# A change to a kernel

A Trainium2 kernel in raw Bass. Each change is traced through the code before it is run; then its result is given, and at the end why.

## The inputs

From the reference program:

~~~python
kernel_name = 'mk_gnn_resnorm_d4_gnn_r32_5a0b48'
~~~

The reference program's inputs, by name, type and shape:

~~~text
x: float32 [3125, 64]
src: int32 [53125]
dst: int32 [53125]
edge_attr_64: float32 [53125, 64]
edge_weight: float32 [53125]
edge_weight_n2: float32 [53125]
L0_gnn_W1: float32 [64, 256]
L0_gnn_a1_src: float32 [8, 32]
L0_gnn_a1_dst: float32 [8, 32]
L0_gnn_b1: float32 [256]
L0_gnn_W2: float32 [256, 64]
L0_gnn_a2_src: float32 [1, 64]
L0_gnn_a2_dst: float32 [1, 64]
L0_gnn_b2: float32 [64]
L1_gnn_Wn: float32 [64, 64]
L1_gnn_bn: float32 [64]
L1_gnn_We1: float32 [64, 64]
L1_gnn_be1: float32 [64]
L1_gnn_We2: float32 [64, 64]
L1_gnn_be2: float32 [64]
L1_gnn_Wc: float32 [64, 64]
L1_gnn_bc: float32 [64]
L1_gnn_Wp: float32 [64, 64]
L1_gnn_bp: float32 [64]
L2_gnn_l1_wq: float32 [64, 128]
L2_gnn_l1_bq: float32 [128]
L2_gnn_l1_wk: float32 [64, 128]
L2_gnn_l1_bk: float32 [128]
L2_gnn_l1_wv: float32 [64, 128]
L2_gnn_l1_bv: float32 [128]
L2_gnn_l1_ws: float32 [64, 64]
L2_gnn_l1_bs: float32 [64]
L2_gnn_l2_wq: float32 [64, 128]
L2_gnn_l2_bq: float32 [128]
L2_gnn_l2_wk: float32 [64, 128]
L2_gnn_l2_bk: float32 [128]
L2_gnn_l2_wv: float32 [64, 128]
L2_gnn_l2_bv: float32 [128]
L2_gnn_l2_ws: float32 [64, 64]
L2_gnn_l2_bs: float32 [64]
L3_gnn_W_low: float32 [64, 64]
L3_gnn_W_high: float32 [64, 64]
L3_gnn_W_mlp: float32 [64, 64]
L3_gnn_av_low: float32 [64, 1]
L3_gnn_av_high: float32 [64, 1]
L3_gnn_av_mlp: float32 [64, 1]
L3_gnn_att_vec: float32 [3, 3]
~~~

## The kernel

This version passes the check below. Parts that the changes do not touch are left out, as marked.

~~~python
from contextlib import ExitStack
import concourse.bass as bass
from concourse import mybir
P = 128
N, D, E = 3125, 64, 53125
KN = -(-N // P)
NPAD = KN * P
T = -(-E // P)
T += -T % 8
EPAD = T * P
G = 8
RING = 4
STEPS = T + KN - 1
S = STEPS + -STEPS % (G * RING)
NG = S // G
REAL = -(-STEPS // G)
HEAD_CHUNKS = [(lo, min(lo + 4, REAL)) for lo in range(0, REAL, 4)]
CHUNKS = [(0, 15), (15, 29), (29, 40), (40, 47), (47, 52), (52, REAL)]
C = 4
TP, SP = T // C, S // C
X1 = D + 1
U = X1 + 1
PER_BANK = 512 // U
HEADS, HID = 8, 32
BIG = 1e30
LOG2 = 0.6931471805599453
EPS = 1e-5
# ... lines 28 to 33 left out
AX = mybir.AxisListType.X
class Signal:
    def __init__(self, handle):
        self.sem, self.base = handle, 0
def build(nc, a, out):
    with ExitStack() as ctx:
        def sb(name, shape, dt=F32):
            return ctx.enter_context(nc.sbuf_tensor(name, shape, dt))
        def sem(name):
            return ctx.enter_context(nc.semaphore(name))
        ps = ctx.enter_context(nc.psum_tensor("ps", [P, 8, 512], F32))
        xs = sb("xs", [P, KN, X1])
        x_all = sb("x_all", [P, S * X1])
        arena = sb("arena", [P, 12800])
        score = sb("score", [P, S * HEADS])
        dsel = sb("dsel", [P, S])
        src_i = sb("src_i", [P, S], I32)
        step_i = sb("step_i", [2, S], I32)[0:1, :]
# ... lines 52 to 57 stand in the diff
        work = sb("work", [P, 6 * 512])
        oh_s, msg = work[:, 0:2 * 512], work[:, 2 * 512:6 * 512]
        wbuf = sb("wbuf", [P, 456])
        small = sb("small", [P, 6 * KN])
        def view(t, at, *shape):
            n = 1
            for k in shape:
                n *= k
            v = t[:, at:at + n]
            if len(shape) == 2:
                v = v.rearrange("p (a b) -> p a b", b=shape[1])
            if len(shape) == 3:
                v = v.rearrange("p (a b c) -> p a b c", b=shape[1], c=shape[2])
            return v
        xa = view(x_all, 0, S, X1)
        loaded = Signal(sem("loaded"))
        stored = Signal(sem("stored"))
        chain = Signal(sem("vector_chain"))
        to_act = Signal(sem("vector_for_scalar"))
        from_act = Signal(sem("scalar_for_vector"))
        to_pe = Signal(sem("vector_for_tensor"))
        from_pe = Signal(sem("tensor_for_vector"))
        pool_done = Signal(sem("pool_done"))
        turned = Signal(sem("turned"))
# ... lines 82 to 87 stand in the diff
            def __getitem__(self, ins):
                chain.base += 1
                ins.then_inc(chain.sem, 1)
                self.eng.wait_ge(chain.sem, chain.base)
        def hand(eng, signal):
            signal.base += 1
            eng.nop().then_inc(signal.sem, 1)
        def load(pairs):
            with nc.Block() as block:
                @block.sync
                def _(sp):
                    for dst, src in pairs:
                        sp.dma_start(dst, src).then_inc(loaded.sem, 16)
                        loaded.base += 16
                    sp.wait_ge(loaded.sem, loaded.base)
        def store(pairs):
            with nc.Block() as block:
                @block.sync
                def _(sp):
                    for dst, src in pairs:
                        sp.dma_start(dst, src).then_inc(stored.sem, 16)
                        stored.base += 16
                    sp.wait_ge(stored.sem, stored.base)
        def dense(sources, weights, dest):
            tensor, scalar, vector = dense_programs(sources, weights, dest)
            with nc.Block() as block:
                @block.tensor
                def _(pe):
                    tensor(pe)
                @block.scalar
                def _(act):
                    scalar(act)
# ... lines 120 to 129 stand in the diff
            def tensor(pe):
                def turn(n):
                    i, nj = blocks[n]
                    if n >= 2:
                        pe.wait_ge(turned_sb.sem, s0 + n - 1)
                    for m in range(M):
                        for j in range(nj):
                            last = nc.tensor.transpose(ps[0:K[m], 3 * (n % 2) + m, j * P:(j + 1) * P],
                                                       sources[m][:, i + j, :], ident[:, :])
                    last.then_inc(turned.sem, 1)
                def multiply(n):
                    i, nj = blocks[n]
                    pe.wait_ge(turned_sb.sem, s0 + n + 1)
                    if n >= 1:
                        pe.wait_ge(taken.sem, k0 + n)
# ... lines 145 to 150 left out
                    last.then_inc(product.sem, 1)
# ... lines 152 to 156 left out
            def scalar(act):
                for n, (i, nj) in enumerate(blocks):
                    act.wait_ge(turned.sem, t0 + n + 1)
                    if n >= 2:
                        act.wait_ge(product.sem, p0 + n - 1)
                    for m in range(M):
                        last = nc.scalar.copy(xT[0:K[m], n % 2, m, 0:nj * P],
                                              ps[0:K[m], 3 * (n % 2) + m, 0:nj * P])
                    last.then_inc(turned_sb.sem, 1)
            def vector(dve):
                for n, (i, nj) in enumerate(blocks):
                    dve.wait_ge(product.sem, p0 + n + 1)
# ... lines 169 to 175 stand in the diff
            product.base += len(blocks)
            taken.base += len(blocks)
            return tensor, scalar, vector
        def on_vector(steps, scalar=()):
            with nc.Block() as block:
                count = [0, 0]
                a0, r0 = to_act.base, from_act.base
                @block.vector
                def _(dve):
                    v = Vector(dve)
                    def ask():
                        count[0] += 1
                        dve.nop().then_inc(to_act.sem, 1)
                        dve.wait_ge(from_act.sem, r0 + count[0])
                    steps(v, ask)
                if scalar:
                    @block.scalar
                    def _(act):
                        for n, run in enumerate(scalar):
                            act.wait_ge(to_act.sem, a0 + n + 1)
                            run().then_inc(from_act.sem, 1)
                to_act.base += len(scalar)
                from_act.base += len(scalar)
        V = nc.vector
        def split(v, x, parts, by_column=False):
            width = x.shape[2]
# ... lines 202 to 206 left out
        def bc(ap, *shape):
            return ap.to_broadcast([ap.shape[0], *shape])
        def layernorm(y, scratch, dest):
            mean, var = small[:, 0:KN], small[:, KN:2 * KN]
            std, inv = small[:, 2 * KN:3 * KN], small[:, 3 * KN:4 * KN]
            def steps(v, ask):
# ... lines 213 to 263 left out
        def take_sums(dest, narrow=False):
# ... lines 265 to 273 left out
        def aggregate(weight, table):
            W = 2 * D
            acc = view(arena, 3584, KN, W)
            at = 3584 + KN * W
            oh, messages = view(arena, at, 2 * G, P), view(arena, at + 2 * G * P, 2 * G, W)
            ready, done = sem_take("messages_ready"), sem_take("batch_multiplied")
            onehot_ready = sem_take("onehots_ready")
            gathered = [sem_take("gathered") for _ in range(RING)]
            with nc.Block() as block:
                pool_gathers(block, table, gathered)
                @block.tensor
                def _(pe):
                    frame_sums(True)
                    for g in range(REAL):
                        blocks = load_steps(step_i, mybir.EngineType.PE, g * G, G)
                        pe.wait_ge(onehot_ready, g + 1)
                        pe.wait_ge(ready, g + 1)
# ... lines 291 to 295 left out
                def _(act):
                    for g in range(REAL):
# ... lines 298 to 300 left out
                        for j in range(G):
                            for h in range(2):
                                last = nc.scalar.activation(messages[:, g % 2 * G + j, h * D:(h + 1) * D], xa[:, g * G + j, 0:D], ACT.Copy,
                                                            scale=weight[:, g * G + j, h:h + 1])
                        last.then_inc(ready, 1)
                @block.vector
                def _(dve):
                    for g in range(REAL):
                        half = slice(g % 2 * G, (g % 2 + 1) * G)
                        if g >= 2:
                            dve.wait_ge(done, g - 1)
                        compare_steps(oh[:, half, :], g * G).then_inc(onehot_ready, 1)
# ... lines 313 to 320 stand in the diff
            RW = X1 if dot else W
            two = H < 8
            Q = 1 if two else 4
            HS = H // Q
            held = 40 if dot else REAL if two else 12
            xr = view(x_all, 0, held * G, RW)
# ... lines 327 to 331 left out
            sum_of = [halves[:, k % (2 if two else 1), :].rearrange("p (k w) -> p k w", w=W) for k in range(2)]
# ... lines 333 to 342 left out
            if dot:
                messages, prod = view(work, 0, 2, G, W), view(x_all, sums_at + 2 * KN * W, G, W)
# ... lines 345 to 348 left out
            rows = view(score, at, 3, S)[0:HS]
# ... lines 350 to 382 left out
            messages_ready, done, summed = sem_take("messages_ready"), sem_take("step_multiplied"), sem_take("step_summed")
            weights_in = sem_take("weights_taken")
# ... lines 385 to 390 left out
            def order():
# ... lines 392 to 422 left out
                    if g + 1 in ends:
                        yield "bend", ends.index(g + 1)
                        parts += [(ends.index(g + 1), k) for k in range(4)]
# ... lines 426 to 431 stand in the diff
                    for g in range(REAL):
                        if g >= 8:
                            pool.wait_ge(gathered[g % 8], 16 * G * (g // 8))
                        if g >= held:
                            pool.wait_ge(done, G * (g - held + 1))
# ... lines 437 to 443 left out
                def _(sp):
                    def load_T(g):
                        what = onehotT_dram[g] if dot else dst_dram[g * G:(g + 1) * G, :].rearrange("s e -> (s e)").partition_broadcast(P)
                        sp.dma_start(ohT[:, g % SLOTS, :], what).then_inc(ohT_in[g % SLOTS], 16)
                    def load_one(g):
                        sp.dma_start(oh[:, g % 2, :], onehot_dram[g]).then_inc(oh_in[g % 2], 16)
                    def load_flags(c):
                        lo, n = chunks[c][0] * G, (chunks[c][1] - chunks[c][0]) * G
                        for q in range(Q):
                            here = slice(q * n, (q + 1) * n)
                            for k, at in enumerate((flag_f, flag_b)):
                                sp.dma_start(at[here], flags_dram[k, lo:lo + n, :].unsqueeze(1).to_broadcast([n, HS, P])).then_inc(flags_in, 16)
                            for k, at in enumerate((in_first, in_last)):
                                sp.dma_start(at[here], flags_dram[k + 2, lo:lo + n, :]).then_inc(flags_in, 16)
                    for g in range(SLOTS):
                        load_T(g)
                    sp.dma_start(rows.rearrange("p n s -> p (n s)"), rows_dram[0:HS, :]).then_inc(rows_in, 16)
# ... lines 461 to 465 left out
                    for what, n in order():
# ... lines 467 to 480 left out
                        if what == "sums" and dot and n[0] + 2 < REAL:
                            sp.wait_ge(done, (n[0] + 1) * G)
                            load_one(n[0] + 2)
                        if what == "softmax" and n[1] == 3 and n[0] + 1 < len(chunks):
                            sp.wait_ge(flags_used, n[0] + 1)
# ... lines 486 to 491 stand in the diff
                        for k in range(2):
                            sp.wait_ge(oh_kept[k], 16 * len(range(k, REAL, 2)))
                @block.tensor
                def _(pe):
# ... lines 496 to 515 left out
                    def softmax(c, k):
                        lo, hi = chunks[c][0] * G, chunks[c][1] * G
# ... lines 518 to 553 left out
                    def sums(s):
# ... lines 555 to 558 left out
                        if s in starts and s:
                            pe.wait_ge(weights_in, starts.index(s) + 1)
# ... lines 561 to 563 left out
                        if two:
                            pe.wait_ge(messages_ready, s + 1)
                        for j in range(G):
                            n = s * G + j
                            if not two:
                                pe.wait_ge(messages_ready, n + 1)
                            if n >= BANKS:
                                pe.wait_ge(summed, n + 2 - BANKS)
                            row = messages[:, s % 2, j, :] if dot else xr[:, n % (held * G), :]
# ... lines 573 to 577 left out
                    if first is not None:
                        first[0](pe)
                        pe.wait_ge(parted, 1)
                    for what, n in order():
                        if what == "scores":
                            scores(n)
                        if what == "softmax":
# ... lines 585 to 590 stand in the diff
                        act.wait_ge(ohT_in[g % SLOTS], 16 * (g // SLOTS + 1))
                        nc.scalar.activation(ohT[:, g % SLOTS, :], ohT[:, g % SLOTS, :], ACT.Abs, bias=minus_lane[:, :]).then_inc(measured, 1)
                        act.wait_ge(measured, count_measured())
                        nc.scalar.activation(ohT[:, g % SLOTS, :], ohT[:, g % SLOTS, :], ACT.Relu, bias=1.0, scale=-1.0).then_inc(ohT_made, 1)
# ... lines 595 to 598 left out
                    def onehots(s):
                        if s >= 2:
                            act.wait_ge(done, (s - 1) * G)
                        for j in range(G):
                            last = nc.scalar.activation(oh[:, s % 2, j * P:(j + 1) * P], lane[:, :], ACT.Abs,
                                                        bias=dsel[:, s * G + j:s * G + j + 1], scale=-1.0)
                        last.then_inc(measured, 1)
                        act.wait_ge(measured, count_measured())
                        nc.scalar.activation(oh[:, s % 2, :], oh[:, s % 2, :], ACT.Relu, bias=1.0, scale=-1.0).then_inc(oh_made, 1)
                    def both_heads(s):
                        c = [k for k, (lo, hi) in enumerate(chunks) if lo <= s < hi][0]
                        act.wait_ge(weights_in, c + 1)
                        if s >= 2:
                            act.wait_ge(done, (s - 1) * G)
                        for j in range(G):
                            n = s * G + j
                            for h in range(2):
# ... lines 616 to 621 stand in the diff
                            act.wait_ge(scores_out, c + 1)
                            nc.scalar.copy(scT[0:m].rearrange("p h e -> p (h e)"), ps[0:m, SOFT, 0:HS * P]).then_inc(scores_in, 1)
                        if k == 3:
# ... lines 625 to 629 left out
                    if first is not None:
                        first[1](act)
                    for what, n in order():
                        if what == "scores" and not dot:
# ... lines 634 to 647 stand in the diff
                    def here(g):
                        return xr[:, g % held * G:(g % held + 1) * G, :]
                    def scores(g):
                        dve.wait_ge(given, g + 1)
                        dve.wait_ge(gathered[g % 8], 16 * G * (g // 8 + 1))
                        if not dot:
                            at = here(g)[:, :, F:F + H]
# ... lines 655 to 668 left out
                    def reduce(g):
                        dve.wait_ge(multiplied, g + 1)
                        V.tensor_reduce(sc[:, g * G:(g + 1) * G, :].rearrange("p g h -> p (g h)"),
                                        prod.rearrange("p g (h x) -> p (g h) x", h=H), AX, ALU.add).then_inc(scored, 1)
                    def softmax(c, k):
                        lo, hi = chunks[c][0] * G, chunks[c][1] * G
# ... lines 675 to 721 left out
                        if k == 3:
# ... lines 723 to 735 left out
                            V.tensor_tensor(scT[0:m], scT[0:m], bwd[0:m], ALU.subtract).then_inc(centred, 1)
                            if not dot:
                                V.tensor_tensor(fwd[0:m], bwd[0:m], is_last[0:m].unsqueeze(1).to_broadcast([m, HS, P]), ALU.mult).then_inc(top_ready, 1)
                            dve.nop().then_inc(flags_used, 1)
                        if k == 4:
# ... lines 741 to 751 left out
                            dve.nop().then_inc(weights_in, 1)
                    def onehots(s):
                        if s >= 2:
                            dve.wait_ge(done, (s - 1) * G)
                            if keep:
                                dve.wait_ge(oh_kept[s % 2], 16 * (s // 2))
                        compare_steps(oh[:, s % 2, :].rearrange("p (j e) -> p j e", j=G), s * G).then_inc(oh_made, 1)
# ... lines 759 to 769 stand in the diff
                        V.tensor_tensor(at, at, row[:, F:F + H].unsqueeze(2).to_broadcast([P, H, hid]), ALU.mult).then_inc(messages_ready, 1)
                    scaled = [0]
                    def scale_up_to(n, last):
                        while not two and scaled[0] <= min(n, last):
                            scale_step(scaled[0])
                            scaled[0] += 1
                    def sums(s, ahead, blocks):
# ... lines 777 to 793 left out
                        for j in range(G):
# ... lines 795 to 798 left out
                            at = sum_of[n % 2][:, bass.ds(blocks[j], 1), :].rearrange("p a w -> p (a w)")
                            V.tensor_tensor(at, at, ps[:, STEP_BANK + n % BANKS, 0:W], ALU.add).then_inc(summed, 1)
                            if j == 3 and ahead is not None:
# ... lines 802 to 808 stand in the diff
                        beside.vector(dve)
                    V.memset(factors, 1.0)
                    V.memset(halves, 0.0).then_inc(summed, 1)
                    if dot:
                        v[V.memset(xr[:, :, D:X1], 1.0)]
                    blocks = load_steps(step_i, mybir.EngineType.DVE, 0, G)
                    for what, n in order():
# ... lines 816 to 821 left out
                        if what == "softmax":
                            softmax(n[0], n[1] + 1)
                        if what == "messages":
                            messages_of(n)
                        if what == "sums":
                            sums(*n, blocks)
                            if n[0] + 1 < REAL:
# ... lines 829 to 834 stand in the diff
            F = row.shape[2]
            none, tot = view(work_at, 0, KN, H), view(work_at, KN * H, KN, H)
            pair = view(work_at, 2 * KN * H, 2, KN, H)
            sums, den, top = acc[:, :, 0:F], acc[:, :, F:F + H], acc[:, :, F + H:F + 2 * H]
# ... lines 839 to 844 stand in the diff
                v[V.tensor_tensor(tot, top, own, ALU.max)]
                v[V.tensor_tensor(pair[:, 0], top, tot, ALU.subtract)]
                v[V.tensor_tensor(pair[:, 1], own, tot, ALU.subtract)]
                ask()
# ... lines 849 to 858 left out
        def order_edges(raw_i, next_i, raw_f, rows, ea_sorted, raw_sorted):
            NB = -(-NPAD // 512)
# ... lines 861 to 865 left out
            idx_i, spare, none, spare_2 = (view(x_all, at + 3 + n, 1).bitcast(I32) for n in range(4))
            places = view(x_all, at + 4 * P + 2 * T, 4 * T).bitcast(I32)
            spare_f = view(x_all, at + 8, 1)
            row, features = view(x_all, at + P, D + 4), view(x_all, at + 2 * P, P)[0:D]
# ... lines 870 to 874 left out
                def _(pool):
                    pool.iota(node_no, [[1, NPAD]], base=0, channel_multiplier=0, allow_small_or_imprecise_dtypes=True)
                    pool.iota(before, [[-1, P]], base=0, channel_multiplier=1, allow_small_or_imprecise_dtypes=True)
                @block.tensor
                def _(pe):
                    pe.wait_ge(flagged, 1)
                    nc.tensor.matmul(ps[:, 0, 0:1], ones, base, start=True, stop=True).then_inc(count_in, 1)
# ... lines 882 to 901 left out
                def _(sp):
                    with if_unsorted(sp):
                        sp.dma_start(ew_in, a["ew"]).then_inc(ea_in, 16)
                        with sp.Fori(0, T) as t:
                            sp.wait_ge(tile_done, t + 1)
                            sp.dma_start(features, a["ea"][bass.ds(t, 1), :, :].rearrange("a d e -> (a d) e")).then_inc(ea_in, 16)
# ... lines 908 to 1012 left out
                def _(pe):
                    with if_unsorted(pe):
                        with pe.Fori(0, T) as t:
                            pe.wait_ge(row_in, t * 16 + 16)
                            nc.tensor.matmul(ps[:, 1, 0:P], ident[:, :], ident[:, :], start=True, stop=True)
                            nc.tensor.transpose(ps[0:D, 0, 0:P], row[:, 0:D], ident[:, :]).then_inc(turned_out, 1)
                @block.vector
                def _(dve):
                    with if_unsorted(dve):
                        with dve.Fori(0, T) as t:
                            dve.wait_ge(turned_out, t + 1)
                            V.tensor_copy(features, ps[0:D, 0, 0:P]).then_inc(features_ready, 1)
                        dve.wait_ge(row_in, 16 * T + 16)
                        V.tensor_copy(raw_f.rearrange("p b t -> p t b"), raw_sorted[:, :, 0:2])
# ... lines 1027 to 1032 left out
        F = HEADS * HID
# ... lines 1034 to 1037 left out
        fill_ready, weights_in = sem_take("fill_ready"), sem_take("first_weights_in")
# ... lines 1039 to 1065 left out
            def _(dve):
                v = Vector(dve)
                V.memset(next_i, NPAD).then_inc(fill_ready, 1)
                V.memset(zeros, 0.0)
                V.memset(xs[:, :, D:X1], 1.0)
                dve.wait_ge(weights_in, 48)
                v[V.tensor_tensor(t1, att1, W1[:, 0:F].unsqueeze(1).to_broadcast([D, 2, F]), ALU.mult)]
                V.tensor_reduce(W1[:, F:F + 2 * HEADS], t1.rearrange("p a (h c) -> p (a h) c", c=HID), AX, ALU.add)
        pool_done.base += 1
        flags_dram = nc.dram_tensor("flags", (4, S, P), F32).ap()
        dst_dram = nc.dram_tensor("dst_in_block", (S, P), BF16).ap()
        rows_dram = nc.dram_tensor("rows", (HEADS, 3 * S), F32).ap()
        tiles_dram = nc.dram_tensor("tiles", (1, S), I32).ap()
        ew_dram = nc.dram_tensor("ew_by_step", (P, S, 2), F32).ap()
        table0 = nc.dram_tensor("table0", (NPAD, HEADS * HID + HEADS), F32).ap()
# ... lines 1081 to 1097 left out
        rows = view(x_all, 9700, 3, S)[0:HEADS]
# ... lines 1099 to 1107 left out
        batches = [(i, min(4, KN - i)) for i in range(0, KN, 4)]
# ... lines 1109 to 1212 left out
                def turn(n):
                    i, nj = batches[n]
                    if n >= 2:
                        pe.wait_ge(nodes_in, n - 1)
                    for j in range(nj):
                        last = nc.tensor.transpose(ps[0:D, 4 + n % 2, j * P:(j + 1) * P], xs[:, i + j, 0:D], ident[:, :])
                    last.then_inc(nodes_turned, 1)
# ... lines 1220 to 1282 left out
            def vector(dve):
                dve.wait_ge(ew_turned, 1)
                V.tensor_copy(ewT.rearrange("p (b c) e -> p b (c e)", b=2), ps[0:TP, 0:2, :]).then_inc(ewT_in, 1)
                dve.wait_ge(ew_out, 1)
                V.tensor_copy(ew_step.rearrange("p s h -> p h s"), ps[:, 2:4, 0:S]).then_inc(ew_taken, 1)
            @staticmethod
            def sync(sp):
                sp.wait_ge(ew_taken, 1)
                sp.dma_start(ew_dram, ew_step).then_inc(stored.sem, 16)
                stored.base += 16
                sp.wait_ge(stored.sem, stored.base)
        def table(name, width):
            return nc.dram_tensor(name, (NPAD, width), F32).ap()
        def rows_of(t):
            return t.rearrange("(k p) d -> p k d", p=P)
        xw = xs[:, :, 0:D]
        node = [view(x_all, n * KN * D, KN, D) for n in range(8)]
        wide_x = view(x_all, 8 * KN * D, KN, 4 * D)
        onehot_dram = nc.dram_tensor("onehots", (REAL, P, G * P), F32).ap()
        onehotT_dram = nc.dram_tensor("onehots_turned", (REAL, P, G * P), BF16).ap()
        acc = attend(table0, HEADS, tab0, HID, HEAD_CHUNKS, beside=EdgeWeights)
# ... lines 1304 to 1316 left out
        def steps(v, ask):
            for n in range(2):
                v[V.tensor_tensor(t2[:, n, :].rearrange("p (m c) -> p m c", m=2), W2a[:, :, 0:D],
                                  att2[:, n:n + 1, :].to_broadcast([P, 2, D]), ALU.mult)]
                v[V.tensor_reduce(W2a[:, :, D + n], t2[:, n, :].rearrange("p (m c) -> p m c", m=2), AX, ALU.add)]
        on_vector(steps)
        neg = view(x_all, 0, KN, 256)
        def steps(v, ask):
            v[V.tensor_tensor(h1, h1, b1.unsqueeze(1).to_broadcast([P, KN, 256]), ALU.add)]
            v[V.tensor_scalar(neg, h1, 0.0, None, ALU.min)]
            ask()
            v[V.tensor_scalar(h1, h1, 0.0, -1.0, ALU.max, ALU.add)]
            v[V.tensor_tensor(h1, h1, neg, ALU.add)]
# ... lines 1330 to 1335 left out
        def steps(v, ask):
            v[V.tensor_copy(row1, h2[:, :, 0:X1])]
            v[V.tensor_copy(b2_keep, b2)]
            v[V.tensor_tensor(own1, h2[:, :, D:X1], h2[:, :, X1:X1 + 1], ALU.add)]
            v[V.scalar_tensor_tensor(out=own1, in0=own1, scalar=0.2, in1=own1, op0=ALU.mult, op1=ALU.max)]
            split(v, h2[:, :, X1:X1 + 1], tab1, by_column=True)
# ... lines 1342 to 1344 left out
        acc = attend(table1, 1, tab1, D, CHUNKS, keep=True)
# ... lines 1346 to 1350 left out
        def steps(v, ask):
            v[V.tensor_tensor(y, y, b2_keep.unsqueeze(1).to_broadcast([P, KN, D]), ALU.add)]
            v[V.tensor_tensor(y, y, xw, ALU.add)]
# ... lines 1354 to 1360 left out
        def steps(v, ask):
            v[V.memset(We1, 0.0)]
            v[V.memset(wbuf[:, 7 * D + 1:7 * D + 2], 0.5)]
# ... lines 1364 to 1374 left out
        acc = view(arena, 0, KN, X1)
# ... lines 1376 to 1381 left out
        ea_in, hid = [sem_take("edge_features") for _ in range(2)], sem_take("hidden_product")
# ... lines 1383 to 1388 left out
        with nc.Block() as block:
# ... lines 1390 to 1470 left out
            def _(dve):
# ... lines 1472 to 1480 left out
                def body(g, r, slot):
# ... lines 1482 to 1493 left out
                    if inside(g):
                        dve.wait_ge(filt, g + 1)
                        V.tensor_tensor(z2.rearrange("p (b g d) -> p b g d", b=2, d=D),
                                        ps[:, 6:8, 0:4 * D].rearrange("p b (g d) -> p b g d", d=D),
                                        be2.unsqueeze(1).unsqueeze(1).to_broadcast([P, 2, G // 2, D]), ALU.add).then_inc(z_ready, 1)
# ... lines 1499 to 1509 left out
        def steps(v, ask):
            v[V.memset(acc[:, :, D:X1], 1.0)]
# ... lines 1512 to 1517 left out
        def steps(v, ask):
            ask()
            ask()
            ask()
            ask()
            v[V.memset(u[:, :, D:X1], 1.0)]
            v[V.scalar_tensor_tensor(out=uu, in0=w, scalar=-LOG2, in1=zz, op0=ALU.add, op1=ALU.add)]
        on_vector(steps, [lambda: nc.scalar.activation(w, zz, ACT.Relu), lambda: nc.scalar.activation(zz, zz, ACT.Abs),
                          lambda: nc.scalar.activation(zz, zz, ACT.Exp, scale=-1.0),
# ... lines 1527 to 1595 stand in the diff
        dense([acc, xw], [Wlh, Wm], h_all)
        feats = small[:, 0:3 * KN].rearrange("p (n k) -> p n k", n=3)
        logits = small[:, 3 * KN:6 * KN].rearrange("p (n k) -> p n k", n=3)
        extra = view(msg, 0, 2, KN)
        y = node[3]
        def steps(v, ask):
# ... lines 1602 to 1645 left out
    arrays["ew"] = np.ascontiguousarray(np.stack([tiles(i["edge_weight"]), tiles(i["edge_weight_n2"])], 1))
# ... lines 1647 to 1674 left out
~~~

## The check

Each version is built for the chip and then run in the instruction-level simulator with its race detector on. The run must end, and the outputs must be finite and agree with the reference within bounds. A version can fail by a data race, a semaphore race, a deadlock, NaN or inf, wrong values, a read of memory that it has not written, or a refusal by the build. The simulator fills memory that was never written with NaN and refuses most reads of bytes that still belong to an earlier tile.

## Change 1, to the kernel above

~~~diff
--- before.py
+++ after.py
@@ -52,6 +52,7 @@
         place_i = sb("place_i", [2, S], I32)[0:1, :]
         unsorted = sb("unsorted", [P, 1], I32)
         minus_lane = sb("minus_lane", [P, 1])
+        has_edges = sb("has_edges", [P, KN])
         zeros = sb("zeros", [2, P])[0:1, :]
         ident = sb("ident", [P, P])
         lane = sb("lane", [P, P])
@@ -82,6 +83,8 @@
         turned_sb = Signal(sem("turned_sb"))
         product = Signal(sem("product"))
         taken = Signal(sem("taken"))
+        normed = Signal(sem("sums_normalised"))
+        finished = Signal(sem("nodes_finished"))
         class Vector:
             def __init__(self, eng):
                 self.eng = eng
@@ -120,10 +123,10 @@
                 @block.vector
                 def _(dve):
                     vector(dve)
-        def dense_programs(sources, weights, dest):
+        def dense_programs(sources, weights, dest, take=None):
             K = [s.shape[2] for s in sources]
             M = len(sources)
-            width = dest.shape[2]
+            width = weights[0].shape[1] if dest is None else dest.shape[2]
             blocks = [(i, min(4, KN - i)) for i in range(0, KN, 4)]
             xT = view(x_all, S * X1 - 2 * 3 * 512, 2, 3, 512)
             t0, s0, p0, k0 = turned.base, turned_sb.base, product.base, taken.base
@@ -169,7 +172,10 @@
                     for b in range(-(-nj // 2)):
                         c = min(2, nj - 2 * b)
                         got = ps[:, 6 + b, :].rearrange("p (c n) -> p c n", c=2)[:, 0:c, 0:width]
-                        last = nc.vector.tensor_copy(dest[:, i + 2 * b:i + 2 * b + c, :], got)
+                        if take is not None:
+                            last = take(i + 2 * b, c, got)
+                        else:
+                            last = nc.vector.tensor_copy(dest[:, i + 2 * b:i + 2 * b + c, :], got)
                     last.then_inc(taken.sem, 1)
             turned.base += len(blocks)
             turned_sb.base += len(blocks)
@@ -313,8 +319,9 @@
                     dve.wait_ge(done, REAL + 1)
                     take_sums(acc)
             return acc
-        def attend(table, H, tab, hid, chunks, first=None, keep=False, beside=None):
+        def attend(table, H, tab, hid, chunks, first=None, keep=False, beside=None, last=None):
             dot = hid is None
+            table_taken = taken.base
             F = 2 * X1 if dot else H * hid
             W = F if dot else F + 2 * H
             width = D if dot else F + H
@@ -426,6 +433,7 @@
                 while queue:
                     yield from next_sum()
             starts = [lo for lo, _ in chunks]
+            ending = last(sum_of) if last is not None else None
             with nc.Block() as block:
                 @block.gpsimd
                 def _(pool):
@@ -486,6 +494,8 @@
                             load_flags(n[0] + 1)
                     if beside is not None:
                         beside.sync(sp)
+                    if ending is not None:
+                        ending[3](sp)
                     if keep:
                         for k in range(SLOTS):
                             sp.wait_ge(ohT_kept[k], 16 * len(range(k, REAL, SLOTS)))
@@ -585,6 +595,8 @@
                             softmax(*n)
                         if what == "sums":
                             sums(n[0])
+                    if ending is not None:
+                        ending[0](pe)
                 @block.scalar
                 def _(act):
                     def turned_onehots(g):
@@ -616,6 +628,13 @@
                                 last = nc.scalar.activation(messages[:, s % 2, j, h * X1:(h + 1) * X1], xr[:, n % (held * G), :], ACT.Copy,
                                                             scale=sc[:, n, h:h + 1])
                         last.then_inc(messages_ready, 1)
+                    def one_head(s):
+                        c = [k for k, (lo, hi) in enumerate(chunks) if lo <= s < hi][0]
+                        act.wait_ge(weights_in, c + 1)
+                        for j in range(G):
+                            row = xr[:, (s * G + j) % (held * G), :]
+                            last = nc.scalar.activation(row[:, 0:F], row[:, 0:F], ACT.Copy, scale=row[:, F:F + 1])
+                        last.then_inc(messages_ready, 1)
                     def softmax(c, k):
                         m = (chunks[c][1] - chunks[c][0]) * G * Q
                         if k == 0:
@@ -634,14 +653,20 @@
                             turned_onehots(n)
                         if what == "messages" and dot:
                             both_heads(n)
+                        if what == "messages" and two and not dot:
+                            one_head(n)
                         if what == "sums" and dot and n[1] is not None:
                             both_heads(n[1])
+                        if what == "sums" and two and not dot and n[1] is not None:
+                            one_head(n[1])
                         if what == "messages" and not two:
                             onehots(n)
                         if what == "sums" and not two and n[1] is not None:
                             onehots(n[1])
                         if what == "softmax":
                             softmax(*n)
+                    if ending is not None:
+                        ending[1](act)
                 @block.vector
                 def _(dve):
                     v = Vector(dve)
@@ -759,11 +784,6 @@
                     def messages_of(s):
                         if two and not dot:
                             onehots(s)
-                        if two and not dot:
-                            for j in range(G):
-                                at = here(s)[:, j, 0:F]
-                                last = V.tensor_scalar(at, at, here(s)[:, j, F:F + 1], None, ALU.mult)
-                            last.then_inc(messages_ready, 1)
                     def scale_step(n):
                         row = xr[:, n % (held * G), :]
                         at = row[:, 0:F].rearrange("p (h c) -> p h c", h=H)
@@ -802,7 +822,7 @@
                                 messages_of(ahead)
                     if first is not None:
                         first[2](dve)
-                        dve.wait_ge(taken.sem, taken.base)
+                        dve.wait_ge(taken.sem, table_taken)
                         split(v, tab, parts)
                         dve.nop().then_inc(parted, 1)
                     if beside is not None:
@@ -829,6 +849,9 @@
                                 blocks = load_steps(step_i, mybir.EngineType.DVE, (n[0] + 1) * G, G)
                     if two:
                         dve.wait_ge(summed, REAL * G + 1)
+                    if ending is not None:
+                        ending[2](dve)
+                    elif two:
                         V.tensor_tensor(sum_of[0], sum_of[0], sum_of[1], ALU.add)
             return sum_of[0]
         def add_self_loop(H, acc, own, row, dest, work_at):
@@ -839,6 +862,8 @@
             sums4, row4, dest4 = (x.rearrange("p k (h c) -> p k h c", h=H) for x in (sums, row, dest))
             def steps(v, ask):
                 v[V.tensor_scalar(none, den, 0.0, None, ALU.is_gt)]
+                if H == 1:
+                    V.tensor_copy(has_edges[:, :], none[:, :, 0])
                 v[V.tensor_tensor(top, top, none, ALU.mult)]
                 v[V.tensor_scalar(none, none, -1.0, BIG, ALU.add, ALU.mult)]
                 v[V.tensor_tensor(top, top, none, ALU.add)]
@@ -1527,69 +1552,197 @@
                           lambda: nc.scalar.activation(zz, zz, ACT.Ln, bias=1.0)])
         y = node[3]
         dense([u], [Wp], y)
-        def steps(v, ask):
-            v[V.tensor_tensor(y, y, xw, ALU.add)]
-        on_vector(steps)
+        table3, table4, table5 = table("table3", D), table("table4", D), table("table5", D)
+        state = view(arena, 11175, KN, X1)
+        own_weights = [view(arena, 9661 + n * 386, 386) for n in range(2)]
+        q_rows, k_rows = ([view(x_all, 20000 + (2 * n + m) * 2 * X1, 2, X1)[0:D] for n in range(2)] for m in range(2))
+        Wlh, Wm = wbuf[:, 0:3 * D], wbuf[0:D, 3 * D:6 * D]
+        att = wbuf[:, 6 * D:6 * D + 9]
+        av = view(score, 2 * S, 3, D)
+        ew = view(score, 0, S, 2)
+        with nc.Block() as block:
+            @block.sync
+            def _(sp):
+                for n in range(2):
+                    l = f"L2_l{n + 1}_"
+                    for dst, src in ((q_rows[n], a[l + "q"]), (k_rows[n], a[l + "k"]),
+                                     (own_weights[n][0:X1, 2 * X1:2 * X1 + D], a[l + "s"]),
+                                     (own_weights[n][0:D, 194:194 + D], a[l + "v"][0:D, 0:D]),
+                                     (own_weights[n][D:P, 194:194 + D], a[l + "v"][0:D, D:2 * D]),
+                                     (own_weights[n][:, 258:258 + 2 * D], a[l + "v"][D, :].partition_broadcast(P))):
+                        sp.dma_start(dst, src).then_inc(loaded.sem, 16)
+                        loaded.base += 16
+            @block.tensor
+            def _(pe):
+                pe.wait_ge(loaded.sem, loaded.base)
+                for n in range(2):
+                    for h in range(2):
+                        last = nc.tensor.matmul(ps[0:X1, n, h * X1:(h + 1) * X1], q_rows[n][:, h, :], k_rows[n][:, h, :],
+                                                start=True, stop=True)
+                last.then_inc(from_pe.sem, 1)
+            @block.vector
+            def _(dve):
+                v = Vector(dve)
+                v[V.tensor_tensor(y, y, xw, ALU.add)]
+                V.memset(state[:, :, D:X1], 1.0)
+                v[V.memset(wbuf[:, 0:6 * D], 0.0)]
+                dve.wait_ge(loaded.sem, loaded.base)
+                dve.wait_ge(from_pe.sem, from_pe.base + 1)
+                for n in range(2):
+                    V.tensor_scalar(own_weights[n][0:X1, 0:2 * X1], ps[0:X1, n, 0:2 * X1], 0.125, None, ALU.mult)
+                    V.tensor_scalar(own_weights[n][:, 194:194 + D], own_weights[n][:, 194:194 + D], 0.5, None, ALU.mult)
+                    bv = own_weights[n][:, 258:258 + 2 * D]
+                    v[V.tensor_tensor(bv[:, 0:D], bv[:, 0:D], bv[:, D:2 * D], ALU.add)]
+                    v[V.tensor_scalar(bv[:, 0:D], bv[:, 0:D], 0.5, None, ALU.mult)]
+        from_pe.base += 1
         layernorm(y, node[4], xw)
-        table3, table4 = table("table3", D), table("table4", D)
-        state = view(arena, 11175, KN, X1)
+        with nc.Block() as block:
+            @block.sync
+            def _(sp):
+                for dst, src in ((Wlh[0:D, 0:D], a["L3_gnn_W_low"]), (Wlh[D:P, D:2 * D], a["L3_gnn_W_high"]),
+                                 (Wm[:, 2 * D:3 * D], a["L3_gnn_W_mlp"]), (att, a["L3_gnn_att_vec"].partition_broadcast(P))):
+                    sp.dma_start(dst, src).then_inc(loaded.sem, 16)
+                    loaded.base += 16
+                sp.dma_start(rows_of(table3), xw).then_inc(stored.sem, 16)
+                stored.base += 16
+                sp.wait_ge(stored.sem, stored.base)
+                sp.wait_ge(loaded.sem, loaded.base)
+        batches = [(i, min(4, KN - i)) for i in range(0, KN, 4)]
+        class Ending:
+            def __init__(self, n, sum_of):
+                self.n, self.sum_of = n, sum_of
+                self.weights = own_weights[n][:, 194:194 + D]
+                self.agg = view(x_all, 0, KN, 2 * D)
+                self.rows_T = view(x_all, 4000, 2, 512)
+                self.y, self.squares = view(x_all, 6000, KN, D), view(x_all, 8000, KN, D)
+                self.mean, self.var, self.std, self.inv = (small[:, k * KN:(k + 1) * KN] for k in range(4))
+                self.normed, self.turned, self.turned_sb = normed.base, turned.base, turned_sb.base
+                self.product, self.taken, self.finished = product.base, taken.base, finished.base
+                self.to_act, self.from_act = to_act.base, from_act.base
+                for signal in (normed, turned, turned_sb, product, taken):
+                    signal.base += len(batches)
+                if n == 1:
+                    finished.base += len(batches)
+                    to_act.base += len(batches)
+                    from_act.base += len(batches)
+            def tensor(self, pe):
+                def turn(b):
+                    i, nj = batches[b]
+                    pe.wait_ge(normed.sem, self.normed + b + 1)
+                    if b >= 2:
+                        pe.wait_ge(turned_sb.sem, self.turned_sb + b - 1)
+                    for j in range(nj):
+                        last = nc.tensor.transpose(ps[:, b % 2, j * P:(j + 1) * P], self.agg[:, i + j, :], ident[:, :])
+                    last.then_inc(turned.sem, 1)
+                turn(0)
+                for b, (i, nj) in enumerate(batches):
+                    if b + 1 < len(batches):
+                        turn(b + 1)
+                    pe.wait_ge(turned_sb.sem, self.turned_sb + b + 1)
+                    if b >= 2:
+                        pe.wait_ge(taken.sem, self.taken + b - 1)
+                    for j in range(nj):
+                        last = nc.tensor.matmul(ps[:, 2 + b % 2, j * D:(j + 1) * D], self.rows_T[:, b % 2, j * P:(j + 1) * P], self.weights,
+                                                start=True, stop=True)
+                    last.then_inc(product.sem, 1)
+            def scalar(self, act):
+                def root(b):
+                    i, nj = batches[b]
+                    act.wait_ge(to_act.sem, self.to_act + b + 1)
+                    nc.scalar.activation(self.std[:, i:i + nj], self.var[:, i:i + nj], ACT.Sqrt).then_inc(from_act.sem, 1)
+                for b, (i, nj) in enumerate(batches):
+                    act.wait_ge(turned.sem, self.turned + b + 1)
+                    if b >= 2:
+                        act.wait_ge(product.sem, self.product + b - 1)
+                    nc.scalar.copy(self.rows_T[:, b % 2, 0:nj * P], ps[:, b % 2, 0:nj * P]).then_inc(turned_sb.sem, 1)
+                    if self.n == 1 and b >= 2:
+                        root(b - 2)
+                if self.n == 1:
+                    root(len(batches) - 2)
+                    root(len(batches) - 1)
+            def vector(self, dve):
+                v = Vector(dve)
+                def normalise(b):
+                    i, nj = batches[b]
+                    sums = self.sum_of[0][:, i:i + nj, :]
+                    v[V.tensor_tensor(sums, sums, self.sum_of[1][:, i:i + nj, :], ALU.add)]
+                    sums = sums.rearrange("p k (h x) -> p k h x", h=2)
+                    inv = small[:, 100:100 + 2 * nj].rearrange("p (k h) -> p k h", h=2)
+                    v[V.tensor_scalar(inv, sums[:, :, :, D], 1e-16, None, ALU.add)]
+                    v[V.reciprocal(inv, inv)]
+                    V.tensor_tensor(self.agg[:, i:i + nj, :].rearrange("p k (h x) -> p k h x", h=2), sums[:, :, :, 0:D],
+                                    inv.unsqueeze(3).to_broadcast([P, nj, 2, D]), ALU.mult).then_inc(normed.sem, 1)
+                    dve.wait_ge(normed.sem, self.normed + b + 1)
+                def take(b):
+                    i, nj = batches[b]
+                    dve.wait_ge(product.sem, self.product + b + 1)
+                    got = ps[:, 2 + b % 2, 0:nj * D].rearrange("p (k d) -> p k d", d=D)
+                    at, old = slice(i, i + nj), state[:, i:i + nj, 0:D]
+                    if self.n == 0:
+                        V.tensor_tensor(old, old, got, ALU.add).then_inc(taken.sem, 1)
+                        return
+                    y, squares = self.y[:, at, :], self.squares[:, at, :]
+                    V.tensor_tensor(y, old, got, ALU.add).then_inc(taken.sem, 1)
+                    dve.wait_ge(taken.sem, self.taken + b + 1)
+                    v[V.tensor_reduce(self.mean[:, at], y, AX, ALU.add)]
+                    v[V.tensor_scalar(self.mean[:, at], self.mean[:, at], 1.0 / D, None, ALU.mult)]
+                    v[V.tensor_tensor(y, y, bc(self.mean[:, at].unsqueeze(2), nj, D), ALU.subtract)]
+                    v[V.tensor_tensor(squares, y, y, ALU.mult)]
+                    v[V.tensor_reduce(self.var[:, at], squares, AX, ALU.add)]
+                    V.tensor_scalar(self.var[:, at], self.var[:, at], 1.0 / D, EPS, ALU.mult, ALU.add).then_inc(to_act.sem, 1)
+                def scale(b):
+                    i, nj = batches[b]
+                    at = slice(i, i + nj)
+                    dve.wait_ge(from_act.sem, self.from_act + b + 1)
+                    v[V.reciprocal(self.inv[:, at], self.std[:, at])]
+                    V.tensor_tensor(xw[:, at, :], self.y[:, at, :], bc(self.inv[:, at].unsqueeze(2), nj, D), ALU.mult).then_inc(finished.sem, 1)
+                normalise(0)
+                normalise(1)
+                for b in range(len(batches)):
+                    if b + 2 < len(batches):
+                        normalise(b + 2)
+                    take(b)
+                    if self.n == 1 and b:
+                        scale(b - 1)
+                if self.n == 1:
+                    scale(len(batches) - 1)
+            def sync(self, sp):
+                if self.n == 1:
+                    sp.wait_ge(normed.sem, self.normed + 1)
+                    for dst, src in [(ew, ew_dram)] + [(av[:, k, :], a[f"L3_gnn_av_{m}"].partition_broadcast(P))
+                                                       for k, m in enumerate(("low", "high", "mlp"))]:
+                        sp.dma_start(dst, src).then_inc(loaded.sem, 16)
+                        loaded.base += 16
+                ready, rows, to = (taken, state, table4) if self.n == 0 else (finished, xs, table5)
+                first = self.taken if self.n == 0 else self.finished
+                for b, (i, nj) in enumerate(batches):
+                    sp.wait_ge(ready.sem, first + b + 1)
+                    sp.dma_start(rows_of(to)[:, i:i + nj, :], rows[:, i:i + nj, 0:D]).then_inc(stored.sem, 16)
+                    stored.base += 16
+                sp.wait_ge(stored.sem, stored.base)
+                sp.wait_ge(loaded.sem, loaded.base)
+            def programs(self):
+                return self.tensor, self.scalar, self.vector, self.sync
         recycle()
         for n, (tab_dram, cur) in enumerate(((table3, xs[:, :, :]), (table4, state))):
-            l = f"L2_l{n + 1}_"
-            qT, kT = (view(x_all, m * 2 * X1, 2, X1)[0:D] for m in range(2))
-            kq = wbuf[0:X1, 0:2 * X1]
-            wv = wbuf[0:X1, 2 * X1:2 * X1 + 2 * D]
-            ws = wbuf[0:X1, 2 * X1 + 2 * D:2 * X1 + 3 * D]
-            load([(qT, a[l + "q"]), (kT, a[l + "k"]), (wv, a[l + "v"]), (ws, a[l + "s"])])
-            with nc.Block() as block:
-                @block.tensor
-                def _(pe):
-                    for h in range(2):
-                        last = nc.tensor.matmul(ps[0:X1, 0, h * X1:(h + 1) * X1], qT[:, h, :], kT[:, h, :], start=True, stop=True)
-                    last.then_inc(from_pe.sem, 1)
-                @block.vector
-                def _(dve):
-                    dve.wait_ge(from_pe.sem, from_pe.base + 1)
-                    V.tensor_scalar(kq, ps[0:X1, 0, 0:2 * X1], 0.125, None, ALU.mult)
-                    V.tensor_scalar(wv, wv, 0.5, None, ALU.mult)
-            from_pe.base += 1
             tab = view(arena, 0, KN, 2 * X1)
-            store([(rows_of(tab_dram), cur[:, :, 0:D])])
-            acc = attend(tab_dram, 2, tab, None, CHUNKS, dense_programs([cur], [kq], tab))
+            bias = own_weights[n][:, 258:258 + D]
+            def take(i, c, got):
+                V.tensor_copy(tab[:, i:i + c, :], got[:, :, 0:2 * X1])
+                for k in range(c):
+                    last = V.scalar_tensor_tensor(out=state[:, i + k, 0:D], in0=bias, scalar=has_edges[:, i + k:i + k + 1],
+                                                  in1=got[:, k, 2 * X1:2 * X1 + D], op0=ALU.mult, op1=ALU.add)
+                return last
+            tensor, scalar, vector = dense_programs([cur], [own_weights[n][0:X1, 0:2 * X1 + D]], None, take)
+            base_taken = taken.base
+            def table_and_base(dve):
+                vector(dve)
+                if n == 1:
+                    dve.wait_ge(taken.sem, base_taken)
+                    Vector(dve)[V.tensor_tensor(state[:, :, 0:D], state[:, :, 0:D], xw, ALU.add)]
+            attend(tab_dram, 2, tab, None, CHUNKS, (tensor, scalar, table_and_base),
+                   last=lambda sum_of: Ending(n, sum_of).programs())
             recycle()
-            agg = view(x_all, 0, KN, 2 * X1)
-            def steps(v, ask):
-                sums = acc.rearrange("p k (h x) -> p k h x", h=2)
-                inv = small[:, 0:2 * KN].rearrange("p (k h) -> p k h", h=2)
-                v[V.tensor_scalar(inv, sums[:, :, :, D], 1e-16, None, ALU.add)]
-                v[V.reciprocal(inv, inv)]
-                v[V.tensor_tensor(agg.rearrange("p k (h x) -> p k h x", h=2), sums,
-                                  inv.unsqueeze(3).to_broadcast([P, KN, 2, X1]), ALU.mult)]
-            on_vector(steps)
-            y = node[4]
-            dense([agg[:, :, 0:X1], agg[:, :, X1:2 * X1], cur], [wv[:, 0:D], wv[:, D:2 * D], ws], y)
-            if n == 0:
-                def steps(v, ask):
-                    v[V.memset(state, 1.0)]
-                    v[V.tensor_copy(state[:, :, 0:D], y)]
-                on_vector(steps)
-        def steps(v, ask):
-            v[V.tensor_tensor(y, y, xw, ALU.add)]
-        on_vector(steps)
-        layernorm(y, node[5], xw)
-        Wlh, Wm = wbuf[:, 0:3 * D], wbuf[0:D, 3 * D:6 * D]
-        av = view(score, 2 * S, 3, D)
-        att = wbuf[:, 6 * D:6 * D + 9]
-        ew = view(score, 0, S, 2)
-        def steps(v, ask):
-            v[V.memset(wbuf[:, 0:6 * D], 0.0)]
-        on_vector(steps)
-        load([(Wlh[0:D, 0:D], a["L3_gnn_W_low"]), (Wlh[D:P, D:2 * D], a["L3_gnn_W_high"]),
-              (Wm[:, 2 * D:3 * D], a["L3_gnn_W_mlp"]), (ew, ew_dram),
-              (att, a["L3_gnn_att_vec"].partition_broadcast(P))]
-             + [(av[:, n, :], a[f"L3_gnn_av_{m}"].partition_broadcast(P)) for n, m in enumerate(("low", "high", "mlp"))])
-        table5 = table("table5", D)
-        store([(rows_of(table5), xw)])
         acc = aggregate(ew, table5)
         h_all = view(x_all, 5 * KN * D, KN, 3 * D)
         hs = [h_all[:, :, n * D:(n + 1) * D] for n in range(3)]
~~~

### Trace

1. Hunks in order.
 - `has_edges` [P,25], 100 B per partition.
 - Signals `normed`, `finished`.
 - `dense_programs` gains `take` and takes its width from the weights when `dest` is None; banks 6 and 7.
 - `attend` gains `last` and `table_taken`, with `ending` run at the tail of sync, tensor, scalar and vector.
 - `one_head` moves the H=1 message scaling from Vector to Scalar (`messages_ready`, `weights_in`).
 - The final addition of the halves becomes `elif two`.
 - `add_self_loop` copies `none` to `has_edges`.
 - Layer 2 is rewritten: `own_weights` (arena 9661..10433), `q_rows`/`k_rows` (x_all 20000..20520), `state` (arena 11175..12800), class `Ending` (banks 0 to 3, `small`, x_all 0..9600), `table5` stored inside the second attend.

2. Constants: KN=25, T=416, STEPS=440, S=448, REAL=55, X1=65, seven batches (six of 4, last of 1).

3. Space, in bytes per partition: x_all 116480, arena 51200, score 14336, work 12288, wbuf 1824, small 600, xs 6500, four S-wide tensors 7168, zeros, ident and lane 1536, two columns 8. Total 211940. `has_edges` makes 212040; padding of tensors to 32 B adds a little over 100. About 208 KiB is usable by the Trainium skill's SBUF page, 212992. It fits, narrowly.

4. `has_edges`. `v[V.tensor_scalar(none, den, ...is_gt)]` waits for completion, then the copy reads `none[:, :, 0]`, [P,25]. The next write of `none` comes after `v[V.tensor_tensor(top, top, none...)]`; Vector is strict FIFO and that wait is on a later instruction than the copy. The H==1 call comes before layer 2, so the buffer is written before its first read.

5. `table_taken`. Could it miss the table's increments? `dense_programs(...)` is evaluated first and already ran `taken.base += len(blocks)`. `Ending.__init__` raises `taken.base` later, inside attend, so the captured value is the table total. Correct.

6. `one_head`, H=1: W=66, held=55, so xr takes 440*66=29040 of 29120 and every row is distinct. Scalar waits `weights_in >= c+1`. Vector issues that `nop` after the chunk's weights; PE reads the same weight columns behind that same count. The lines writing them are left out. The gather's arrival reaches Scalar through Vector's `gathered` waits. One `messages_ready` per group matches `pe.wait_ge(messages_ready, s + 1)`. Group 0 comes from the "messages" event, later ones from such an event or from "sums" with `n[1]`, as with Vector's `messages_of`. Vector still makes `onehots(s)`. Could Scalar stall the order? The weights for `ahead` had to precede that event in Vector's program, since Vector multiplied by them there. No cycle.

7. Setup block. SP issues 12 loads; PE and Vector wait on `loaded.base`, raised by the sync body that comes first. Matmul K=64, M=65, N=65, banks 0 and 1. Vector waits `from_pe.base + 1`, then reads. Columns: 0:130 product, 130:194 `s`, 194:258 `v`, 258:386 bias, totalling 386. The bias add and scale are both chained. `v` rows 0..63 hold head 0 and 64..127 head 1, matching agg order (h x). The factor 0.5 is applied to both parts.

8. Zeroing then loading wbuf: the memset is in the first block, the loads in a later one. q_rows at 20000 clears node[3] (4800..6400) and node[4] (6400..8000). `xw` is stored to table3 after layernorm, in a block that waits on `stored`.

9. Table `take`. Width 194 in a 256-column half of a bank; N=194 is within one bank. `scalar_tensor_tensor` has SBUF in0, one PSUM in1, and an SBUF pointer scalar: legal. For n=1, `cur` is `state` while take writes `state`. Is a row overwritten before PE turns it? take(block n) follows product n, which follows the transposes of block n on PE; later blocks are other rows. The residual add waits `base_taken`, the full count. The multiply lines are left out.

10. Arena in the dot attends: tab ends at 3250; the rest of the allocation is left out. Whether it reaches 9661..10433 cannot be settled from printed lines. `state` ends exactly at 12800.

11. Ending buffers. Vector reaches it after `dve.wait_ge(summed, REAL * G + 1)`: all matmuls are finished and so the messages they consumed. agg 0..3200, rows_T 4000..5024, y 6000..7600, squares 8000..9600 lie inside the xr ring (20800), by then unread. `prod` sits at `sums_at + 2 * KN * W`, so the sums precede it in x_all; the line fixing `sums_at` is left out, though the old code also wrote agg at 0 while reading those sums. `small` use ends at 108 of 150.

12. Banks. turn(2) rewrites bank 0 after `turned_sb` base+1, copy 0 done. Copy 2 rewrites rows_T half 0 after product base+1. Matmul 2 rewrites bank 2 after taken base+1, take 0 done. Last trip b=6: turned_sb +5, product +5 and taken +5 are the same pattern. Scalar reads only banks 0 and 1, Vector 2 and 3, so there is no shared bank.

13. Deadlock for n=1. Vector: normalise 0, 1, 2, take 0, normalise 3, take 1, scale 0. scale 0 needs root(0), issued after Scalar's copy 2, which needs turn(2), which needs normed +3 (done) and turned_sb +1. PE issues turn(2) in trip 1 before its matmul. Middle, b=3: scale(2) needs copy 4, needing normalise(4), done at b=2. End, b=6: scale(5) needs root(5), after Scalar's loop; scale(6) needs root(6) and to_act +7 from take(6). Closed.

14. normalise: the sum, epsilon and reciprocal are chained; the final multiply increments `normed`, and PE waits b+1. Operands are [P,nj,2,64] with a broadcast inverse. The multiply uses only 64 columns per head; the dropped ones column is restored as bias times `has_edges`, equal to den/(den+1e-16) as 0 or 1. Mean, variance and root follow layernorm; y stays centred for scale.

15. Ending.sync. n=0: state rows leave after `taken`, table4. n=1: the score region (0..1088) is loaded after `normed` +1, when weights are no longer read; xs rows leave after `finished`. Both wait for full totals of `stored` and `loaded`, so partial DMA counts are never relied on. Is state complete before the store? In n=0 the in-place add carries the `taken` increment itself.

16. wbuf now holds Wlh, Wm and att through the attends, where kq, wv and ws lived before. `aggregate` reuses arena 3584..10880 only after own_weights is dead.

17. Weighing: no printed line yields a fault. The riskiest access is table `take` writing `state` while PE turns `state`, closed by `dve.wait_ge(product.sem, p0 + n + 1)`. Residual risk is in the left-out arena layout and weight writes. The forecast is that the version passes.

Verdict before the run: it passes the check (chance of passing: 77 in 100).

### Result

The version passed the check. It also gave the right result on a Trainium2 chip.

## Why change 1 passed

A near version deadlocked:

~~~text
DeadlockException: Deadlock detected!
simulate(): machine quiescent with 5 timeline(s) still parked — deadlock:
  The program has branches, so an instruction said to be still to come may never run.
  Core 0: SP is stuck at I-64808 (DMACopy, kernel.py:1719): nodes_finished (Sem113) is 7 and must be >= 8. Everything found on this core that adds to it has run; DVE I-84933 (TensorTensor, kernel.py:1697) is the last in program order.
[cut]
~~~

From that version to this one:

~~~diff
--- before.py
+++ after.py
@@ -1620,7 +1620,8 @@
                 self.product, self.taken, self.finished = product.base, taken.base, finished.base
                 self.to_act, self.from_act = to_act.base, from_act.base
-                for signal in (normed, turned, turned_sb, product, taken, finished):
+                for signal in (normed, turned, turned_sb, product, taken):
                     signal.base += len(batches)
                 if n == 1:
+                    finished.base += len(batches)
                     to_act.base += len(batches)
                     from_act.base += len(batches)
~~~

The easiest place to break was the bookkeeping of a signal that only one of the two endings raises. The rule comes from the code: a wait target is a saved base plus a count, so `base` may grow only by increments that really run.

`Ending` is built for n = 0 and n = 1 over shared signals. `normed`, `turned`, `turned_sb`, `product` and `taken` gain seven increments in each. `finished` is incremented only in `scale`, which `vector` calls only under `self.n == 1`. Here `finished.base += len(batches)` stands under `if n == 1:`, so `self.finished` is 0 when the second ending is built. SP then waits for 1 to 7, and seven `scale` calls supply them.

The near version raised `finished.base` in the common loop. The first ending left the base at 7 with no increment made. The second saved 7, and its first wait, `sp.wait_ge(ready.sem, first + b + 1)`, asked for 8. The message says exactly this: `nodes_finished` is 7 and must be >= 8, everything found that adds to it has run, and the last such instruction is a DVE TensorTensor. `to_act` and `from_act` sit under the same guard. This version passed in the simulator and gave the right result on the chip.

The trace in hindsight. The forecast was right. 

Steps 12 and 13 did most of the work on the new pipeline, with correct counts for `turned_sb`, `product`, `taken` and the roots. The real trap was left unclosed: step 15 says "xs rows leave after `finished`" but never computes the target, and step 13 writes "Closed" without tracing SP. The missing sum is base 0, targets 1 to 7, seven increments.

The pass ends the doubts of steps 6 and 10 about left-out weight and arena lines, and of step 11 about `sums_at`, for this version. Step 3's padding figure was a guess; the build accepted the sizes.

To carry over. When one class serves several phases over shared semaphores with host-side bases, count for each phase and signal the increments that really run, and check that the base grows by that number before the next phase saves it.
